# A change to a kernel

A Trainium2 kernel in raw Bass. Each change is traced through the code before it is run; then its result is given, and at the end why.

## The inputs

The reference program's inputs, by name, type and shape:

~~~text
x: float32 [128, 32, 128]
ctx_2048: float32 [128, 257, 256]
mask_BxS2_if0: int32 [128, 257]
L0_xattn_Wq: float32 [128, 1024]
L0_xattn_Wkv: float32 [256, 2048]
L0_xattn_null_kv: float32 [2, 64]
L0_xattn_Wout: float32 [1024, 128]
L0_xattn_ln_scale: float32 [128]
L0_xattn_ln_bias: float32 [128]
L0_attn_Wq: float32 [128, 128]
L0_attn_bq: float32 [128]
L0_attn_Wk: float32 [128, 128]
L0_attn_bk: float32 [128]
L0_attn_Wv: float32 [128, 128]
L0_attn_bv: float32 [128]
L0_attn_Wo: float32 [128, 128]
L0_attn_bo: float32 [128]
L0_attn_temperature: float32 []
L0_attn_landmark_idx: int32 [64]
L0_ffn_w_router: float32 [8, 128]
L0_ffn_w_up: float32 [8, 512, 128]
L0_ffn_b_up: float32 [8, 512]
L0_ffn_w_down: float32 [8, 128, 512]
L0_ffn_b_down: float32 [8, 128]
L1_xattn_W_in: float32 [128, 128]
L1_xattn_b_in: float32 [128]
L1_xattn_g_res: float32 [128]
L1_xattn_g_init: float32 [256]
L1_attn_in_proj_w: float32 [512, 128]
L1_attn_conv_weight: float32 [256, 4]
L1_attn_conv_bias: float32 [256]
L1_attn_A_log: float32 [16]
L1_attn_D: float32 [256]
L1_attn_delta_w: float32 [16, 256]
L1_attn_delta_b: float32 [16]
L1_attn_B_w: float32 [16, 256]
L1_attn_C_w: float32 [16, 256]
L1_attn_out_proj_w: float32 [128, 256]
L1_ffn_scale: float32 [128]
L1_ffn_gate_w: float32 [16, 128]
L1_ffn_gate_b: float32 [16]
L1_ffn_mlp1_w: float32 [16, 256, 128]
L1_ffn_mlp1_b: float32 [16, 256]
L1_ffn_mlp2_w: float32 [16, 128, 128]
L1_ffn_mlp2_b: float32 [16, 128]
L2_xattn_w_qkv: float32 [384, 128]
L2_xattn_w_proj: float32 [128, 128]
L2_xattn_b_proj: float32 [128]
L2_attn_ln1_w: float32 [128]
L2_attn_ln1_b: float32 [128]
L2_attn_ln2_w: float32 [128]
L2_attn_ln2_b: float32 [128]
L2_attn_Wr: float32 [128, 128]
L2_attn_Wk: float32 [128, 128]
L2_attn_Wv: float32 [128, 128]
L2_attn_Wo: float32 [128, 128]
L2_attn_decay: float32 [128]
L2_attn_u: float32 [128]
L2_attn_Wfk: float32 [512, 128]
L2_attn_Wfv: float32 [128, 512]
L2_attn_Wfr: float32 [128, 128]
L2_ffn_in_proj_w: float32 [384, 128]
L2_ffn_in_proj_b: float32 [384]
L2_ffn_out_w: float32 [128, 128]
L2_ffn_out_b: float32 [128]
L2_ffn_ln1_g: float32 [128]
L2_ffn_ln1_b: float32 [128]
L2_ffn_router_w: float32 [8, 128]
L2_ffn_router_b: float32 [8]
L2_ffn_w1: float32 [8, 128, 128]
L2_ffn_b1: float32 [8, 128]
L2_ffn_w2: float32 [8, 128, 128]
L2_ffn_b2: float32 [8, 128]
L2_ffn_ln2_g: float32 [128]
L2_ffn_ln2_b: float32 [128]
L3_xattn_W_in: float32 [128, 128]
L3_xattn_b_in: float32 [128]
L3_xattn_g_res: float32 [128]
L3_xattn_g_init: float32 [256]
L3_attn_W_qkv: float32 [384, 128]
L3_attn_W_out: float32 [128, 128]
L3_attn_b_out: float32 [128]
L3_attn_rel_emb: float32 [257, 16]
L3_ffn_W1: float32 [512, 128]
L3_ffn_b1: float32 [512]
L3_ffn_W2: float32 [128, 512]
L3_ffn_b2: float32 [128]
~~~

## The kernel

This version passes the check below. Parts that the changes do not touch are left out, as marked.

~~~python
from contextlib import ExitStack
import numpy as np
import concourse.bass as bass
from concourse import mybir
ALU = mybir.AluOpType
ACT = mybir.ActivationFunctionType
F32 = mybir.dt.float32
I32 = mybir.dt.int32
AX = mybir.AxisListType.X
ds = bass.ds
B, S, D = 128, 32, 128
TOK = B * S
P = 128
TILES = TOK // P
BT = P // S
CHUNK = 512
# ... lines 17 to 21 left out
H16 = 16
DH = 8
# ... lines 24 to 29 left out
    def __init__(self, eng, sem, base=0, per=None):
        self.eng, self.sem, self.base, self.per, self.n = eng, sem, base, per, 0
# ... lines 32 to 41 left out
    def sem(self, name):
        self.sems.append(self.nc.alloc_semaphore(name=name))
        return self.sems[-1]
# ... lines 45 to 54 left out
    def sb(name, shape, dt=F32):
        return ctx.enter_context(nc.sbuf_tensor(name, list(shape), dt))
    def ps(name, shape):
        return ctx.enter_context(nc.psum_tensor(name, list(shape), F32))
    return sb, ps
def bcast(ap, axis, n):
    ap = ap.unsqueeze(axis)
    shape = list(ap.shape)
    shape[axis] = n
    return ap.broadcast_to(shape)
def normalise(k, name, src, gain=None, bias=None, twice=False, keep=None,
# ... lines 66 to 68 left out
    with ctx:
        sb, ps = buffers(nc, ctx)
# ... lines 71 to 83 left out
        psT = ps(f"{name}_psT", [P, 2, CHUNK])
        loaded = k.sem(f"{name}_loaded")
# ... lines 86 to 93 left out
        turned = k.sem(f"{name}_turned")
        stored = k.sem(f"{name}_stored")
# ... lines 96 to 100 left out
        RUN = 4
        HALF = TC * RUN
# ... lines 103 to 261 left out
        sb, ps = buffers(nc, ctx)
# ... lines 263 to 270 left out
        xs = sb(f"{name}_xs", [P, 2, CHUNK])
# ... lines 272 to 280 left out
        mx = sb(f"{name}_mx", [P, TC])
# ... lines 282 to 289 left out
        loaded = k.sem(f"{name}_loaded")
        xs_ready = k.sem(f"{name}_xs_ready")
        logits_ready = k.sem(f"{name}_logits_ready")
        shifted = k.sem(f"{name}_shifted")
        exp_done = k.sem(f"{name}_exp_done")
# ... lines 295 to 473 left out
        sb, ps = buffers(nc, ctx)
# ... lines 475 to 481 left out
        slot = sb("dp_slot", [P, 1])
        part = sb("dp_part", [P, 1])
# ... lines 484 to 498 left out
        loaded = k.sem("dp_loaded")
# ... lines 500 to 513 left out
        stored = k.sem("dp_stored")
# ... lines 515 to 533 left out
            def _(g):
                g.memset(ones[:], 1.0).then_inc(ones_set, 1)
                g.memset(expo[:], -0.5).then_inc(ones_set, 1)
                g.wait_ge(ones_set, 2)
                g.wait_ge(meansq_ready, 1)
                g.tensor_tensor(rms[:], sumsq[:], expo[:], ALU.pow).then_inc(rms_ready, 1)
# ... lines 540 to 603 left out
        sb, ps = buffers(nc, ctx)
# ... lines 605 to 607 left out
        xs = sb(f"{name}_xs", [P, 2, CHUNK])
        patch = sb(f"{name}_patch", [P, 2, TC, D])
        psP = ps(f"{name}_psP", [P, 2, CHUNK])
        loaded = k.sem(f"{name}_loaded")
        xs_ready = k.sem(f"{name}_xs_ready")
        projected = k.sem(f"{name}_projected")
# ... lines 614 to 620 left out
            def _(sp):
                sp.dma_start(w[:], k.a[f"{prefix}_wT"]).then_inc(loaded, 16)
                sp.dma_start(b_row[:], k.a[f"{prefix}_b_in"].partition_broadcast(P)).then_inc(loaded, 16)
                sp.dma_start(g_row[:], k.a[f"{prefix}_g_init"][0:D].partition_broadcast(P)).then_inc(loaded, 16)
            @block.scalar
            def _(act):
                act.sem_inc(xs_ready, FREE)
                with act.Fori(0, CHUNKS // 2) as i:
                    for b in range(2):
                        c = i * 2 + b
                        act.wait_ge(projected, c + 1)
                        act.activation(xs[:, b, :], k.XT[:, ds(c * CHUNK, CHUNK)], ACT.Copy).then_inc(xs_ready, 1)
# ... lines 633 to 677 left out
        sb, ps = buffers(nc, ctx)
# ... lines 679 to 701 left out
        psS = ps("m_psS", [P, 4, CHUNK])
        loaded = k.sem("m_loaded")
        ones_set = k.sem("m_ones_set")
        a_ready = k.sem("m_a_ready")
        projected = k.sem("m_projected")
# ... lines 707 to 712 left out
        exp_done = k.sem("m_exp_done")
# ... lines 714 to 726 left out
            def _(sp):
                for to, name in ((w_in, "L1_attn_w_in"), (w_conv, "L1_attn_w_conv"), (b_conv, "L1_attn_b_conv"),
                                 (d_skip, "L1_attn_d_skip"), (w_dbc, "L1_attn_w_dbc"), (w_out, "L1_attn_w_out")):
                    sp.dma_start(to[:], k.a[name]).then_inc(loaded, 16)
                sp.dma_start(b_delta[:], k.a["L1_attn_delta_b"].unsqueeze(1)).then_inc(loaded, 16)
                sp.dma_start(a_log[:], k.a["L1_attn_A_log"].unsqueeze(1)).then_inc(loaded, 16)
            @block.gpsimd
            def _(g):
                g.memset(ones[:], 1.0).then_inc(ones_set, 1)
# ... lines 736 to 739 left out
                def project(j):
                    pe.wait_ge(conv_done, j * 2)
                    pe.wait_ge(gate_done, j * 2)
                    for f in range(4):
                        pe.matmul(psI[:, f], w_in[:, f], k.XT[:, ds(j * CHUNK, CHUNK)],
                                  start=True, stop=True).then_inc(projected, 1)
# ... lines 746 to 859 left out
def network(k, name, wu, bu, wd, bd=None, wg=None, ternary=False):
# ... lines 861 to 863 left out
    with ctx:
        sb, ps = buffers(nc, ctx)
# ... lines 866 to 874 left out
        xs = sb(f"{name}_xs", [P, 2, CHUNK])
# ... lines 876 to 881 left out
        loaded = k.sem(f"{name}_loaded")
# ... lines 883 to 887 left out
        xs_ready = k.sem(f"{name}_xs_ready")
# ... lines 889 to 899 left out
        with nc.Block() as block:
# ... lines 901 to 953 left out
            def _(act):
                act.wait_ge(loaded, LOADS * 16)
                with act.Fori(0, CHUNKS // 2) as i:
                    for b in range(2):
# ... lines 958 to 960 left out
                        for n in range(N):
# ... lines 962 to 964 left out
                            act.activation(relu[:, n] if gated else hT[:, b, n], psH[:, n], ACT.Relu,
                                           bias=b_up[:, n:n + 1] if bu else 0.0).then_inc(relu_done, 1)
# ... lines 967 to 1016 left out
def layer2_attn(k):
# ... lines 1018 to 1021 left out
    WAY = 2 * BC
    with ctx:
        sb, ps = buffers(nc, ctx)
# ... lines 1025 to 1031 left out
        kk = sb("r_kk", [P, WAY, S])
# ... lines 1033 to 1044 left out
        both = sb("r_both", [P, BC, S])
        mixed = sb("r_mixed", [P, CHUNK])
        psI = ps("r_psI", [P, 3, CHUNK])
        psO = ps("r_psO", [P, CHUNK])
        loaded = k.sem("r_loaded")
        w_ready = k.sem("r_w_ready")
        projected = k.sem("r_projected")
# ... lines 1052 to 1068 left out
        with nc.Block() as block:
            @block.sync
            def _(sp):
                sp.dma_start(w_rkv[:], k.a["L2_attn_w_rkv"]).then_inc(loaded, 16)
                sp.dma_start(w_out[:], k.a["L2_attn_w_out"]).then_inc(loaded, 16)
                sp.dma_start(decay[:], k.a["L2_attn_decay"].unsqueeze(1)).then_inc(loaded, 16)
                sp.dma_start(bonus[:], k.a["L2_attn_u"].unsqueeze(1)).then_inc(loaded, 16)
            @block.tensor
            def _(pe):
                pe.wait_ge(loaded, 64)
                def project(j):
                    pe.wait_ge(inputs_ready, j * 6)
                    for f in range(3):
                        pe.matmul(psI[:, f], w_rkv[:, f], k.XT[:, ds(j * CHUNK, CHUNK)],
                                  start=True, stop=True).then_inc(projected, 1)
# ... lines 1084 to 1186 left out
def layer3_attn(k):
# ... lines 1188 to 1191 left out
    G = 4
    W = TC * G * S
    with ctx:
        sb, ps = buffers(nc, ctx)
# ... lines 1196 to 1199 left out
        bias = sb("a_bias", [P, G, G * S])
        own_head = sb("a_own_head", [P, G])
        own_batch = sb("a_own_batch", [P, G])
        xs = sb("a_xs", [P, CHUNK])
        qs = sb("a_qs", [P, CHUNK])
        km = sb("a_km", [P, TC, G, P])
        vs = sb("a_vs", [P, CHUNK])
        vm = sb("a_vm", [P, TC, H16, G, DH])
        sc = sb("a_sc", [P, G, TC * G, S])
        mx = sb("a_mx", [P, G, TC * G])
        pt = sb("a_pt", [P, G, TC, G, S])
        ob = sb("a_ob", [S, TC, G, H16, DH])
        ot = sb("a_ot", [P, CHUNK])
        rows = sb("a_rows", [P, TC, D])
        psA = ps("a_psA", [P, 3, CHUNK])
        psS = ps("a_psS", [P, G, W])
        psO = ps("a_psO", [P, CHUNK])
        loaded = k.sem("a_loaded")
        xs_ready = k.sem("a_xs_ready")
# ... lines 1219 to 1221 left out
        q_ready = k.sem("a_q_ready")
        k_ready = k.sem("a_k_ready")
        v_ready = k.sem("a_v_ready")
        vm_ready = k.sem("a_vm_ready")
        scores_done = k.sem("a_scores_done")
        shifted = k.sem("a_shifted")
        exp_done = k.sem("a_exp_done")
        turned = k.sem("a_turned")
        context_done = k.sem("a_context_done")
        context_ready = k.sem("a_context_ready")
        context_turned = k.sem("a_context_turned")
# ... lines 1233 to 1238 left out
        with nc.Block() as block:
            @block.sync
            def _(sp):
                for to, name in ((w_qk, "L3_attn_w_qk"), (w_v, "L3_attn_w_v"), (w_out, "L3_attn_w_outT"),
                                 (bias, "L3_attn_bias"), (own_head, "own_head"), (own_batch, "own_batch")):
                    sp.dma_start(to[:], k.a[name]).then_inc(loaded, 16)
                sp.dma_start(b_row[:], k.a["L3_attn_b_out"].partition_broadcast(P)).then_inc(loaded, 16)
            @block.tensor
            def _(pe):
                pe.wait_ge(loaded, 16 * 7)
                def scores(i):
# ... lines 1250 to 1270 left out
                def contexts(i):
# ... lines 1272 to 1289 left out
                    for t in range(TC):
                        mm = pe.matmul(psO[:, t * P:(t + 1) * P], ot[:, t * P:(t + 1) * P], w_out[:],
                                       start=True, stop=True)
                    mm.then_inc(out_done, 1)
                scores(0)
                with pe.Fori(0, CHUNKS - 1) as i:
                    scores(i + 1)
# ... lines 1297 to 1299 left out
            def _(act):
                def inputs(i):
                    act.wait_ge(v_in, i)
                    act.activation(xs[:], k.XT[:, ds(i * CHUNK, CHUNK)], ACT.Copy).then_inc(xs_ready, 1)
                    act.wait_ge(q_in, i + 1)
                    act.wait_ge(scores_done, i * G)
                    act.activation(qs[:], psA[:, 0], ACT.Copy, scale=DH ** -0.5).then_inc(q_ready, 1)
                    act.wait_ge(v_in, i + 1)
                    act.wait_ge(vm_ready, i)
                    act.activation(vs[:], psA[:, 2], ACT.Copy).then_inc(v_ready, 1)
                def exponentials(i):
                    act.wait_ge(shifted, i + 1)
                    act.activation(sc[:], sc[:], ACT.Exp).then_inc(exp_done, 1)
                def outputs(i, tiles):
                    for t in tiles:
                        act.wait_ge(context_done, i * TC + t + 1)
                        act.activation(ob[:, t].rearrange("p b h d -> p h b d"),
                                       psO[0:S, :].rearrange("p (h b d) -> p h b d", h=H16, b=G),
                                       ACT.Copy).then_inc(context_ready, 1)
                    if TC - 1 in tiles:
                        act.wait_ge(context_turned, i + 1)
                        act.activation(ot[:], psA[:, 0], ACT.Copy).then_inc(ot_ready, 1)
                inputs(0)
                exponentials(0)
                with act.Fori(0, CHUNKS - 1) as i:
                    inputs(i + 1)
                    outputs(i, (0, 1))
                    exponentials(i + 1)
# ... lines 1328 to 1330 left out
            def _(g):
                g.wait_ge(loaded, 16 * 7)
                with g.Fori(0, CHUNKS) as i:
                    g.wait_ge(v_ready, i + 1)
                    g.wait_ge(context_done, i * TC)
                    g.nop(nofuse=True)
                    for t in range(TC):
                        val = g.tensor_tensor(vm[:, t],
                                              bcast(vs[:, t * P:(t + 1) * P].rearrange("p (h d) -> p h d", d=DH), 2, G),
                                              bcast(bcast(own_batch[:], 1, H16), 3, DH), ALU.mult)
                    val.then_inc(vm_ready, 1)
            @block.vector
            def _(v):
                v.wait_ge(loaded, 16 * 7)
                def softmax(i):
                    ln = Chain(v, link, i * LINKS, LINKS)
                    v.wait_ge(k_in, i + 1)
                    v.wait_ge(scores_done, i * G)
                    v.tensor_tensor(km[:].rearrange("p t q j -> p q t j"),
                                    bcast(psA[:, 1].rearrange("p (t j) -> p t j", t=TC), 1, G),
                                    bcast(bcast(own_head[:], 2, TC), 3, P), ALU.mult).then_inc(k_ready, 1)
                    for r in range(G):
                        v.wait_ge(scores_done, i * G + r + 1)
                        v.tensor_tensor(sc[:, r].rearrange("p (t q) j -> p t (q j)", t=TC),
                                        psS[:, r].rearrange("p (t c) -> p t c", t=TC), bcast(bias[:, r], 1, TC),
                                        ALU.add).then_inc(scores_read[r], 1)
                    v.wait_ge(scores_read[G - 1], i + 1)
                    ln(v.tensor_reduce(mx[:], sc[:], AX, ALU.max))
                    v.tensor_tensor(sc[:], sc[:], bcast(mx[:], 3, S), ALU.subtract).then_inc(shifted, 1)
                    v.wait_ge(exp_done, i + 1)
                    ln(v.tensor_reduce(mx[:], sc[:], AX, ALU.add))
                    ln(v.reciprocal(mx[:], mx[:]))
                    ln(v.tensor_tensor(sc[:], sc[:], bcast(mx[:], 3, S), ALU.mult))
                    v.wait_ge(context_done, i * TC)
                    v.transpose(pt[:].rearrange("p r t q i -> p (r t q i)"),
                                sc[:].rearrange("p r w j -> p (r w j)")).then_inc(turned, 1)
                    v.wait_ge(turned, i + 1)
                    ln.done()
                def add(i):
                    v.wait_ge(out_done, i + 1)
                    v.tensor_tensor(rows[:], psO[:].rearrange("p (t d) -> p t d", t=TC), bcast(b_row[:], 1, TC),
# ... lines 1372 to 1380 left out
def project(k, name, w_name, b_name, dest):
    nc = k.nc
    ctx = Stage(k)
    with ctx:
        sb, ps = buffers(nc, ctx)
        w = sb(f"{name}_w", [P, D])
        b_row = sb(f"{name}_b_row", [P, D])
        xs = sb(f"{name}_xs", [P, 2, CHUNK])
        rows = sb(f"{name}_rows", [P, 2, TC, D])
        psP = ps(f"{name}_psP", [P, 2, CHUNK])
        loaded = k.sem(f"{name}_loaded")
        xs_ready = k.sem(f"{name}_xs_ready")
        projected = k.sem(f"{name}_projected")
# ... lines 1394 to 1396 left out
        with nc.Block() as block:
            @block.sync
            def _(sp):
                sp.dma_start(w[:], k.a[w_name]).then_inc(loaded, 16)
                sp.dma_start(b_row[:], k.a[b_name].partition_broadcast(P)).then_inc(loaded, 16)
            @block.scalar
            def _(act):
                with act.Fori(0, CHUNKS // 2) as i:
                    for b in range(2):
                        c = i * 2 + b
                        act.wait_ge(projected, c + 1)
                        act.activation(xs[:, b, :], k.XT[:, ds(c * CHUNK, CHUNK)], ACT.Copy).then_inc(xs_ready, 1)
            @block.tensor
            def _(pe):
                pe.sem_inc(projected, FREE)
                pe.wait_ge(loaded, 32)
                with pe.Fori(0, CHUNKS // 2) as i:
                    for b in range(2):
                        c = i * 2 + b
                        pe.wait_ge(xs_ready, c + 1)
                        pe.wait_ge(added, c + 1)
                        for t in range(TC):
                            mm = pe.matmul(psP[:, b, t * P:(t + 1) * P], xs[:, b, t * P:(t + 1) * P], w[:],
                                           start=True, stop=True)
                        mm.then_inc(projected, 1)
            @block.vector
            def _(v):
                v.sem_inc(added, FREE)
                with v.Fori(0, CHUNKS // 2) as i:
                    for b in range(2):
                        c = i * 2 + b
                        v.wait_ge(projected, c + 1 + FREE)
                        v.wait_ge(added, c + 1)
                        v.tensor_tensor(rows[:, b], psP[:, b].rearrange("p (t d) -> p t d", t=TC),
                                        bcast(b_row[:], 1, TC), ALU.add).then_inc(summed, 1)
                        v.wait_ge(summed, c + 1)
                        at = dest[:, ds(c * CHUNK, CHUNK)]
                        v.tensor_tensor(at, at, rows[:, b].rearrange("p t d -> p (t d)"), ALU.add).then_inc(added, 1)
def batch_attention(k):
# ... lines 1436 to 1442 stand in the diff
        b_q = sb("b_b_q", [P, 1])
# ... lines 1444 to 1472 stand in the diff
        max_done = k.sem("b_max_done")
        shifted = k.sem("b_shifted")
        exp_done = k.sem("b_exp_done")
# ... lines 1476 to 1484 stand in the diff
            def _(sp):
                sp.dma_start(w_qkv[:], k.a["L2_ffn_w_qkv"]).then_inc(loaded, 16)
                sp.dma_start(b_q[:], k.a["L2_ffn_in_proj_b"][0:D].unsqueeze(1)).then_inc(loaded, 16)
# ... lines 1488 to 1652 stand in the diff
    batch_attention(k)
    project(k, "bp", "L2_ffn_out_wT", "L2_ffn_out_b", k.H)
    normalise(k, "n2g", k.H, gain="L2_ffn_ln1_g", bias="L2_ffn_ln1_b", keep=k.H, whole=True)
    mixture(k, "f2", 8, 1, k.H, "assign", "L2_ffn_wr", "L2_ffn_router_b", "L2_ffn_wu", "L2_ffn_bu", "L2_ffn_wd",
            "L2_ffn_b2")
    normalise(k, "n2h", k.H, gain="L2_ffn_ln2_g", bias="L2_ffn_ln2_b", add_to=k.X)
def layer2_xattn(k):
    nc = k.nc
    normalise(k, "n2x", k.X)
    ctx = Stage(k)
    G = 4
    GROUPS = BC // G
    NG = B // G
    NK = KEYS + S
    TAIL = S + 1
    KT = 3
    Q_AT, K_AT, OUT_AT = 9, 10, 3
    with ctx:
        sb, ps = buffers(nc, ctx)
        w_qk = sb("x_w_qk", [P, 2, D])
        w_v = sb("x_w_v", [P, D])
        w_proj = sb("x_w_proj", [P, D])
        b_row = sb("x_b_row", [P, D])
        own_head = sb("x_own_head", [P, G])
        ones = sb("x_ones", [P, S])
        klast = sb("x_klast", [P, B])
        xs = sb("x_xs", [P, 2, CHUNK])
        qs = sb("x_qs", [P, CHUNK])
        qm = sb("x_qm", [P, 2, BC, G, S])
        kc = sb("x_kc", [P, 2, G, NK])
        kown = sb("x_kown", [P, 2, BC, S])
        vc = sb("x_vc", [P, 2, G, 2, P])
        vt = sb("x_vt", [P, 2, G, P])
        sc = sb("x_sc", [P, 2, G, NK])
        mx = sb("x_mx", [P, 2, G])
        pt = sb("x_pt", [P, 2, KT, CHUNK])
        om = sb("x_om", [P, 2, G, S])
        nd = sb("x_nd", [P, 2, 2, P])
        rec = sb("x_rec", [P, 2, P])
        ot = sb("x_ot", [P, 2, P])
        psA = ps("x_psA", [P, CHUNK])
        psS = ps("x_psS", [P, G, CHUNK])
        psT = ps("x_psT", [P, 2, CHUNK])
        psO = ps("x_psO", [P, 2, P])
        loaded = k.sem("x_loaded")
        cleared = k.sem("x_cleared")
        kc_loaded = [k.sem(f"x_kc{n}_loaded") for n in range(2)]
        vc_loaded = [k.sem(f"x_vc{n}_loaded") for n in range(2)]
        xs_ready = k.sem("x_xs_ready")
        q_in = k.sem("x_q_in")
        k_in = k.sem("x_k_in")
        q_ready = k.sem("x_q_ready")
# ... lines 1705 to 1710 left out
        scores_done = k.sem("x_scores_done")
        negated = k.sem("x_negated")
        exp_done = k.sem("x_exp_done")
        turned = k.sem("x_turned")
        turn_read = [k.sem(f"x_turn{t}_read") for t in range(KT)]
        context_done = k.sem("x_context_done")
        masked = k.sem("x_masked")
        picked = k.sem("x_picked")
        inverted = k.sem("x_inverted")
# ... lines 1720 to 1723 left out
        with nc.Block() as block:
            @block.sync
            def _(sp):
                for to, name in ((w_qk, "L2_xattn_w_qk"), (w_v, "L2_xattn_w_v"), (w_proj, "L2_xattn_w_projT"),
                                 (own_head, "own_head")):
# ... lines 1729 to 1732 left out
                sp.wait_ge(cleared, 2)
                def load(m, slot, fresh):
                    if not fresh:
                        sp.wait_ge(scores_done, (m - 1) * G * 2)
                        sp.nop(nofuse=True)
                    sp.dma_start(kc[:, slot, :, 0:2 * P],
                                 k.a["ctxT"][ds(m * G, G), 0:P, 0:2 * P].rearrange("b c n -> c b n"))\
                        .then_inc(kc_loaded[slot], 16)
                    if not fresh:
                        sp.wait_ge(context_done, (m - 1) * G)
                        sp.nop(nofuse=True)
                    for j in range(2):
                        sp.dma_start(vc[:, slot, :, j, :],
                                     k.a["ctx"][ds(m * G, G), j * P:(j + 1) * P, P:2 * P].rearrange("b n c -> n b c"))\
                            .then_inc(vc_loaded[slot], 16)
                    sp.dma_start(vt[S:TAIL, slot], k.a["ctx_last"][ds(m * G, G), P:2 * P].unsqueeze(0))\
                        .then_inc(vc_loaded[slot], 16)
# ... lines 1750 to 1755 left out
            def _(g):
                g.memset(vt[:], 0.0).then_inc(cleared, 1)
                g.memset(pt[:], 0.0).then_inc(cleared, 1)
                g.wait_ge(loaded, LOADS * 16)
                def keys(m, slot, h, j, pair):
                    g.wait_ge(kc_loaded[slot], (pair + 1) * 16)
                    g.nop(nofuse=True)
                    g.tensor_copy(kc[:, slot, :, 2 * P:NK - 1], kown[:, h, j * G:(j + 1) * G])
                    g.tensor_copy(kc[:, slot, :, NK - 1], klast[:, ds(m * G, G)]).then_inc(klast_ready, 1)
                def bias(i):
                    at = k.X[:, ds(i * CHUNK, CHUNK)].rearrange("p (t d) -> p t d", t=TC)
                    g.tensor_tensor(at, at, bcast(b_row[:], 1, TC), ALU.add).then_inc(bias_added, 1)
                def normal(m, slot, early):
                    g.wait_ge(inverted, m + 1)
                    if not early:
                        g.wait_ge(out_done, m - 1)
                    g.nop(nofuse=True)
                    g.tensor_tensor(ot[:, slot], nd[:, slot, 0], rec[:, slot], ALU.mult).then_inc(ot_ready, 1)
                def chunk(i, h, first, last):
                    bias(i)
                    for q in range(GROUPS):
# ... lines 1777 to 1779 left out
                        if q < GROUPS - 1:
                            keys(m + 1, (q + 1) % 2, h, q + 1, i * 2 + (q + 1) // 2)
                        elif not last:
                            g.wait_ge(kself_ready, i + 2)
                            keys(m + 1, 0, 1 - h, 0, i * 2 + 2)
                g.wait_ge(kself_ready, 1)
                keys(0, 0, 0, 0, 0)
# ... lines 1787 to 1793 left out
            def _(pe):
                pe.wait_ge(loaded, LOADS * 16)
                def queries(i, h):
                    pe.wait_ge(xs_ready, i + 1)
                    pe.matmul(psA[:], w_qk[:, 0], xs[:, h], start=True, stop=True).then_inc(q_in, 1)
                def keys(i, h):
                    pe.wait_ge(q_ready, i + 1)
                    pe.matmul(psA[:], w_qk[:, 1], xs[:, h], start=True, stop=True).then_inc(k_in, 1)
                def values(h, q):
                    for j in range(G):
                        at = (q * G + j) * S
                        mm = pe.matmul(psA[0:S, j * P:(j + 1) * P], xs[:, h, at:at + S], w_v[:],
                                       start=True, stop=True)
                    mm.then_inc(vself_in, 1)
                def scores(i, h, b, first):
# ... lines 1809 to 1822 left out
                def turn(n, c, t):
# ... lines 1824 to 1834 left out
                def contexts(i, n, c, first):
# ... lines 1836 to 1844 left out
                    for which in range(2):
                        for t in range(KT):
                            for r in range(G):
                                if which == 1:
                                    val = ones[:]
                                elif t < 2:
                                    val = vc[:, q % 2, c % G, t, r * S:(r + 1) * S]
                                else:
                                    val = vt[:, q % 2, c % G, r * S:(r + 1) * S]
# ... lines 1854 to 1907 left out
            def _(act):
                act.wait_ge(loaded, LOADS * 16)
                act.wait_ge(cleared, 2)
                def tokens(i, h, first):
                    if not first:
                        act.wait_ge(vself_in, (i - 1) * GROUPS)
                    act.activation(xs[:, h], k.XT[:, ds(i * CHUNK, CHUNK)], ACT.Copy).then_inc(xs_ready, 1)
                def queries(i):
                    act.wait_ge(q_in, i + 1)
                    act.wait_ge(qm_ready, i)
                    act.activation(qs[:], psA[:], ACT.Copy, scale=DH ** -0.5).then_inc(q_ready, 1)
                def keys(i, h, first):
                    act.wait_ge(k_in, i + 1)
                    if not first:
                        act.wait_ge(klast_ready, (i - 1) * GROUPS)
                    act.activation(kown[:, h].rearrange("p b j -> p (b j)"), psA[:], ACT.Copy).then_inc(kself_ready, 1)
                def values(i, q, first):
                    m = i * GROUPS + q
                    act.wait_ge(vself_in, m + 1)
                    if not (first and q < 2):
                        act.wait_ge(context_done, (m - 1) * G)
                    act.activation(vt[0:S, q % 2].rearrange("p b c -> p (b c)"), psA[0:S, :],
                                   ACT.Copy).then_inc(vself_ready, 1)
# ... lines 1931 to 1937 left out
                def exponentials(n, b, rows, first):
                    for r in rows:
                        act.wait_ge(negated, n * 2 + r // 2 + 1)
                        if r == 0 and not (first and b < 2):
                            act.wait_ge(turned, (n - 1) * KT)
                        act.activation(sc[:, b % 2, r], psS[:, r, 0:NK], ACT.Exp,
                                       bias=mx[:, b % 2, r:r + 1]).then_inc(exp_done, 1)
# ... lines 1945 to 1971 left out
            def _(v):
                v.wait_ge(loaded, LOADS * 16)
                v.wait_ge(cleared, 2)
                def queries(i, h, first):
                    v.wait_ge(q_ready, i + 1)
                    if not first:
                        v.wait_ge(scores_done, (i - 1) * BC * 2)
                    v.tensor_tensor(qm[:, h].rearrange("p b q i -> p q b i"),
                                    bcast(qs[:].rearrange("p (b i) -> p b i", b=BC), 1, G),
                                    bcast(bcast(own_head[:], 2, BC), 3, S), ALU.mult).then_inc(qm_ready, 1)
                def maxima(n, b):
                    for half in range(2):
                        v.wait_ge(scores_done, n * 2 + half + 1)
                        two = mx[:, b % 2, half * 2:half * 2 + 2]
                        v.tensor_reduce(two, psS[:, half * 2:half * 2 + 2, 0:NK], AX, ALU.max, negate=True)\
                            .then_inc(negated, 1)
# ... lines 1988 to 2037 left out
def layer0_attn(k):
    nc = k.nc
    normalise(k, "n0a", k.X)
    G = 4
    V = DH + 1
# ... lines 2043 to 2052 left out
def kernel_matrices(k, q_dram, k_dram, r_dram):
    nc = k.nc
    G = 4
    V = DH + 1
    LINKS = 3
    ctx = Stage(k)
    with ctx:
        sb, ps = buffers(nc, ctx)
# ... lines 2061 to 2065 left out
        own_head = sb("l_own_head", [P, G])
# ... lines 2067 to 2069 left out
        xs = sb("l_xs", [P, CHUNK])
        kk = sb("l_kk", [P, 2, CHUNK])
# ... lines 2072 to 2075 left out
        norm = sb("l_norm", [P, TC, 2, H16])
        dist = sb("l_dist", [P, 2, G, TC * G, S])
        turn = sb("l_turn", [P, G, TC * G, S])
        vm = sb("l_vm", [P, TC, H16, G, V])
        rb = sb("l_rb", [S, 2, G, H16, V])
        psA = ps("l_psA", [P, 2, CHUNK])
        psS = ps("l_psS", [P, G, CHUNK])
        psR = ps("l_psR", [P, 2, CHUNK])
        loaded = k.sem("l_loaded")
        consts_set = k.sem("l_consts_set")
        xs_ready = k.sem("l_xs_ready")
# ... lines 2087 to 2093 left out
        scores_done = k.sem("l_scores_done")
        scores_read = [k.sem(f"l_scores{r}_read") for r in range(G)]
        dist_ready = k.sem("l_dist_ready")
        exp_done = k.sem("l_exp_done")
        turned = k.sem("l_turned")
# ... lines 2099 to 2138 left out
                def project(i):
                    pe.wait_ge(xs_ready, i + 1)
                    for f in range(4):
                        if f < 2:
                            pe.wait_ge(tok_read, i * TC)
                        else:
                            pe.wait_ge(in_read, i * 4 + f - 1)
                        pe.matmul(psA[:, f % 2], w_kq[:, f], xs[:], start=True, stop=True).then_inc(in_done, 1)
# ... lines 2147 to 2208 left out
                def exponentials(i):
                    for m in range(2):
                        act.wait_ge(dist_ready, i * 2 + m + 1)
                        act.activation(dist[:, m], dist[:, m], ACT.Exp, scale=ninv[:]).then_inc(exp_done, 1)
# ... lines 2213 to 2289 left out
def landmark_solve(k, k_dram, r_dram, y_dram, REG, NL, J):
    nc = k.nc
    V = DH + 1
    RUN = 4
    ctx = Stage(k)
    with ctx:
        sb, ps = buffers(nc, ctx)
# ... lines 2297 to 2312 left out
        ROWS = 8
        loaded = k.sem("s_loaded")
# ... lines 2315 to 2318 left out
        stored = k.sem("s_stored")
# ... lines 2320 to 2400 left out
    G = 4
    V = DH + 1
# ... lines 2403 to 2405 left out
        sb, ps = buffers(nc, ctx)
# ... lines 2407 to 2409 left out
        pt = sb("y_pt", [P, G, TC, G, S])
        yy = sb("y_yy", [P, TC, H16, V])
        ym = sb("y_ym", [P, TC, H16, G, V])
        rec = sb("y_rec", [S, H16, G])
        ob = sb("y_ob", [S, TC, G, H16, DH])
        ot = sb("y_ot", [P, CHUNK])
        rows = sb("y_rows", [P, TC, D])
        psO = ps("y_psO", [P, 2, 2, CHUNK])
        psT = ps("y_psT", [P, CHUNK])
        psP = ps("y_psP", [P, CHUNK])
        loaded = k.sem("y_loaded")
# ... lines 2421 to 2423 left out
        context_done = k.sem("y_context_done")
        context_ready = k.sem("y_context_ready")
        context_turned = k.sem("y_context_turned")
# ... lines 2427 to 2496 left out
            def _(act):
                with act.Fori(0, CHUNKS) as i:
                    act.wait_ge(context_turned, i + 1)
                    act.activation(ot[:], psT[:], ACT.Copy).then_inc(ot_ready, 1)
# ... lines 2501 to 2531 left out
        sb, ps = buffers(nc, ctx)
# ... lines 2533 to 2542 left out
def context_weights(k, w, w256_dram, nv_dram):
    nc = k.nc
    DK = 64
    ctx = Stage(k)
    with ctx:
        sb, ps = buffers(nc, ctx)
# ... lines 2549 to 2557 left out
        loaded = k.sem("d_loaded")
        filled = k.sem("d_filled")
        taken = k.sem("d_taken")
        stored = k.sem("d_stored")
# ... lines 2562 to 2631 left out
def context_attention(k, w, w256_dram, nv_dram, att):
    nc = k.nc
    G = 4
# ... lines 2635 to 2638 left out
    NK = KEYS + 1
# ... lines 2640 to 2644 left out
        sb, ps = buffers(nc, ctx)
# ... lines 2646 to 2651 left out
        sc = sb("c_sc", [P, 2, G, NK])
        nm = sb("c_nm", [P, 2, G])
        mx = sb("c_mx", [P, 2, G])
# ... lines 2655 to 2657 left out
        pt = sb("c_pt", [P, 2, 2, CHUNK])
# ... lines 2659 to 2663 left out
        psS = ps("c_psS", [P, G, CHUNK])
        psT = ps("c_psT", [P, 2, CHUNK])
        psO = ps("c_psO", [P, CHUNK])
# ... lines 2667 to 2676 left out
        scores_done = k.sem("c_scores_done")
# ... lines 2678 to 2680 left out
        exp_done = k.sem("c_exp_done")
# ... lines 2682 to 2684 left out
        turned = [k.sem(f"c_turned{t}") for t in range(2)]
        pt_ready = [k.sem(f"c_pt{t}_ready") for t in range(2)]
        context_done = k.sem("c_context_done")
# ... lines 2688 to 2855 left out
                        def queries(j):
                            if filling:
                                pe.wait_ge(q_read, before + j)
                                if j == 5 and not (first and b == 2):
                                    pe.wait_ge(out_read, i * 2 + b // BT)
                                pe.nop(nofuse=True)
                                fill(psQ, i * 2 + b // BT + 1, j)
# ... lines 2863 to 2906 left out
                def context(i, b, half):
                    n = i * NB + b - 2
                    act.wait_ge(context_done, n * 2 + half + 1)
                    act.activation(ot[:, half, :, (b - 2) % BT], psO[:].rearrange("p (h i) -> p h i", i=S),
                                   ACT.Copy).then_inc(ot_ready, 1)
# ... lines 2912 to 3001 left out
        def sb(name, shape, dt=F32):
            return ctx.enter_context(nc.sbuf_tensor(name, list(shape), dt))
        k.X = sb("X", [P, TOK])
        k.XT = sb("XT", [P, TOK])
        k.ident = sb("ident", [P, P])
# ... lines 3007 to 3010 left out
            def _(sp):
                sp.dma_start(k.X[:].rearrange("p (t d) -> p t d", t=TILES),
                             args["x"].rearrange("(t p) d -> p t d", p=P)).then_inc(x_in, 16)
                sp.dma_start(k.ident[:], args["ident"]).then_inc(x_in, 16)
                sp.wait_ge(x_in, 32)
# ... lines 3016 to 3023 left out
            def _(sp):
                sp.dma_start(out.rearrange("(t p) d -> p t d", p=P),
                             k.X[:].rearrange("p (t d) -> p t d", t=TILES)).then_inc(x_out, 16)
                sp.wait_ge(x_out, 16)
# ... lines 3028 to 3116 left out
    part = np.arange(P)
# ... lines 3118 to 3138 left out
~~~

## The check

Each version is built for the chip and then run in the instruction-level simulator with its race detector on. The run must end, and the outputs must be finite and agree with the reference within bounds. A version can fail by a data race, a semaphore race, a deadlock, NaN or inf, wrong values, a read of memory that it has not written, or a refusal by the build. The simulator fills memory that was never written with NaN and refuses most reads of bytes that still belong to an earlier tile. The race detector takes semaphore waits and drains, with what follows from them, as order. Queue order serves between TensorE's matmuls and transposes, except in the row-tile case below; on another engine it does not order a compute instruction's write after an earlier compute instruction's read, whatever the distance. It also counts as data races, when nothing orders them, two engines on one PSUM bank and 32-partition quadrant, reads included; two matmuls from different row tiles of one tiling mode into one bank and quadrant; and two Pool instructions in which different Q7 cores both read or both write the same 16 partitions, the cores being counted from each operand's start partition. A wait on an engine's compute instruction covers its earlier compute instructions. Most reads of SBUF or PSUM bytes last written under another tensor's name are refused, padding included.

## Change 1, to the kernel above

~~~diff
--- before.py
+++ after.py
@@ -1436,7 +1436,8 @@
     nc = k.nc
     ctx = Stage(k)
     G = 4
-    V = DH + 1
+    VS = 4
+    HALF = H16 // 2
     with ctx:
         sb, ps = buffers(nc, ctx)
         w_qkv = sb("b_w_qkv", [P, 3, D])
@@ -1444,29 +1445,31 @@
         b_k = sb("b_b_k", [P, 1])
         b_v = sb("b_b_v", [P, D])
         own_head = sb("b_own_head", [P, G])
-        xs = sb("b_xs", [P, P])
-        qs = sb("b_qs", [P, P])
-        km = sb("b_km", [P, G, P])
+        xs = sb("b_xs", [P, 2, P])
+        qs = sb("b_qs", [P, 2, P])
+        kk = sb("b_kk", [P, P])
+        km = sb("b_km", [P, 2, G, P])
         vs = sb("b_vs", [P, P])
-        va = sb("b_va", [P, H16, V])
+        vm = sb("b_vm", [P, VS, G, G * (S + DH)])
+        om = sb("b_om", [P, G * (S + DH)])
         mx = sb("b_mx", [P, H16])
-        sc = sb("b_sc", [P, H16, P])
+        sc = sb("b_sc", [P, 2, H16, P])
         pt = sb("b_pt", [P, H16, P])
-        rec = sb("b_rec", [P, H16])
-        ob = sb("b_ob", [P, H16, DH])
+        rec = sb("b_rec", [P, P])
         psA = ps("b_psA", [P, CHUNK])
         psS = ps("b_psS", [P, G, CHUNK])
         psT = ps("b_psT", [P, 2, CHUNK])
-        psO = ps("b_psO", [P, CHUNK])
-        O = psO[:, 0:H16 * V].rearrange("p (h d) -> p h d", d=V)
-        OT = psO[:, 256:256 + P]
+        psO = ps("b_psO", [P, 2, P])
         XTpos = k.XT[:].rearrange("p (b l) -> p l b", l=S)
+        S16 = psS[:].rearrange("p r (q j) -> p (r q) j", q=G)
         loaded = k.sem("b_loaded")
+        cleared = k.sem("b_cleared")
         consts_set = k.sem("b_consts_set")
         xs_ready = k.sem("b_xs_ready")
-        qkv_in = k.sem("b_qkv_in")
+        projected = k.sem("b_projected")
         q_ready = k.sem("b_q_ready")
         k_ready = k.sem("b_k_ready")
+        km_ready = k.sem("b_km_ready")
         v_taken = k.sem("b_v_taken")
         v_ready = k.sem("b_v_ready")
         scores_done = k.sem("b_scores_done")
@@ -1476,9 +1479,7 @@
         turned = k.sem("b_turned")
         pt_ready = k.sem("b_pt_ready")
         context_done = k.sem("b_context_done")
-        rec_ready = k.sem("b_rec_ready")
-        context_ready = k.sem("b_context_ready")
-        context_turned = k.sem("b_context_turned")
+        inverted = k.sem("b_inverted")
         stored = k.sem("b_stored")
         with nc.Block() as block:
             @block.sync
@@ -1488,165 +1489,176 @@
                 sp.dma_start(b_k[:], k.a["L2_ffn_in_proj_b"][D:2 * D].unsqueeze(1)).then_inc(loaded, 16)
                 sp.dma_start(b_v[:], k.a["L2_ffn_in_proj_b"][2 * D:].partition_broadcast(P)).then_inc(loaded, 16)
                 sp.dma_start(own_head[:], k.a["own_head"]).then_inc(loaded, 16)
+            @block.gpsimd
+            def _(g):
+                def tokens(s, slot, fresh):
+                    if not fresh:
+                        g.wait_ge(projected, s - 1)
+                        g.nop(nofuse=True)
+                    g.tensor_copy(xs[:, slot].unsqueeze(1), XTpos[:, ds(s, 1), :]).then_inc(xs_ready, 1)
+                def keys(s, slot):
+                    g.wait_ge(k_ready, s + 1)
+                    g.nop(nofuse=True)
+                    g.tensor_tensor(km[:, slot], bcast(kk[:], 1, G), bcast(own_head[:], 2, P), ALU.mult)\
+                        .then_inc(km_ready, 1)
+                def values(s, slot):
+                    g.wait_ge(v_taken, s + 1)
+                    g.nop(nofuse=True)
+                    g.tensor_tensor(vm[:, slot].rearrange("p r (q x) -> p r q x", x=S + DH)[:, :, :, 0:DH],
+                                    vs[:].rearrange("p (r q d) -> p r q d", q=G, d=DH),
+                                    b_v[:].rearrange("p (r q d) -> p r q d", q=G, d=DH), ALU.add).then_inc(v_ready, 1)
+                tokens(0, 0, True)
+                tokens(1, 1, True)
+                g.memset(om[:], 0.0).then_inc(cleared, 1)
+                g.memset(vm[:], 0.0).then_inc(cleared, 1)
+                g.wait_ge(loaded, 80)
+                g.wait_ge(cleared, 2)
+                for s in range(2):
+                    keys(s, s)
+                    values(s, s)
+                with g.Fori(0, S // VS - 1) as i:
+                    for b in range(VS):
+                        tokens(i * VS + b + 2, b % 2, False)
+                        keys(i * VS + b + 2, b % 2)
+                        values(i * VS + b + 2, (b + 2) % VS)
+                for b in range(2):
+                    tokens(S - 2 + b, b, False)
+                    keys(S - 2 + b, b)
+                    values(S - 2 + b, VS - 2 + b)
             @block.tensor
             def _(pe):
                 pe.wait_ge(loaded, 80)
-                def project(s):
+                pe.wait_ge(consts_set, 2)
+                def project(s, slot, fresh):
                     pe.wait_ge(xs_ready, s + 1)
-                    pe.wait_ge(q_ready, s)
-                    pe.wait_ge(k_ready, s)
-                    pe.wait_ge(v_taken, s)
-                    pe.matmul(psA[:, 0:P], w_qkv[:, 0], xs[:], start=True, stop=True)
-                    pe.matmul(psA[:, P:2 * P], w_qkv[:, 1], xs[:], start=True, stop=True)
-                    pe.matmul(psA[:, 2 * P:3 * P], xs[:], w_qkv[:, 2], start=True, stop=True).then_inc(qkv_in, 1)
-                def scores(s):
+                    if not fresh:
+                        pe.wait_ge(v_taken, s)
+                    pe.nop(nofuse=True)
+                    pe.matmul(psA[:, 0:P], w_qkv[:, 0], xs[:, slot], start=True, stop=True)
+                    pe.matmul(psA[:, P:2 * P], w_qkv[:, 1], xs[:, slot], start=True, stop=True)
+                    pe.matmul(psA[:, 2 * P:3 * P], xs[:, slot], w_qkv[:, 2], start=True, stop=True)\
+                        .then_inc(projected, 1)
+                def scores(s, slot, fresh):
                     pe.wait_ge(q_ready, s + 1)
-                    pe.wait_ge(k_ready, s + 1)
-                    pe.wait_ge(shifted, s)
+                    pe.wait_ge(km_ready, s + 1)
+                    if not fresh:
+                        pe.wait_ge(shifted, s * 2)
+                    pe.nop(nofuse=True)
                     for r in range(G):
-                        mm = pe.matmul(psS[:, r], qs[r * S:(r + 1) * S, :],
-                                       km[r * S:(r + 1) * S].rearrange("p q j -> p (q j)"), start=True, stop=True)
+                        mm = pe.matmul(psS[:, r], qs[r * S:(r + 1) * S, slot, :],
+                                       km[r * S:(r + 1) * S, slot].rearrange("p q j -> p (q j)"), start=True, stop=True)
                     mm.then_inc(scores_done, 1)
-                def turn_context(s):
-                    pe.wait_ge(context_ready, s + 1)
-                    pe.transpose(OT, ob[:].rearrange("p h d -> p (h d)"), k.ident[:]).then_inc(context_turned, 1)
-                def context(s):
-                    pe.wait_ge(exp_done, s + 1)
+                def turn(s, slot, fresh):
                     for r in range(G):
-                        pe.wait_ge(pt_ready, s * G + r + 1)
+                        if r % 2 == 0:
+                            pe.wait_ge(exp_done, s * 2 + r // 2 + 1)
+                        if not (fresh and r < 2):
+                            pe.wait_ge(pt_ready, s * G + r - 1)
+                        pe.nop(nofuse=True)
                         for q in range(G):
-                            mm = pe.transpose(psT[:, r % 2, q * P:(q + 1) * P], sc[:, r * G + q], k.ident[:])
+                            mm = pe.transpose(psT[:, r % 2, q * P:(q + 1) * P], sc[:, slot, r * G + q], k.ident[:])
                         mm.then_inc(turned, 1)
+                def context(s, slot, fresh):
                     pe.wait_ge(v_ready, s + 1)
-                    pe.wait_ge(stored, s)
-                    for h in range(H16):
-                        if h % G == 0:
-                            pe.wait_ge(pt_ready, s * G + h // G + 1 + 2)
-                        mm = pe.matmul(O[:, h], pt[:, h], va[:, h], start=True, stop=True)
+                    pe.wait_ge(pt_ready, (s + 1) * G)
+                    if not fresh:
+                        pe.wait_ge(stored, s)
+                    pe.nop(nofuse=True)
+                    for which in range(2):
+                        for q in range(G):
+                            for r in range(G):
+                                val = vm[:, slot, r, q * S:(q + 1) * S] if which == 0 else om[:, q * S:(q + 1) * S]
+                                mm = pe.matmul(psO[r * S:(r + 1) * S, which], val, pt[:, r * G + q],
+                                               start=(q == 0), stop=(q == G - 1))
                     mm.then_inc(context_done, 1)
-                project(0)
-                scores(0)
-                project(1)
-                scores(1)
-                project(2)
-                context(0)
-                with pe.Fori(0, S - 3) as i:
-                    scores(i + 2)
-                    turn_context(i)
-                    project(i + 3)
-                    context(i + 1)
-                scores(S - 1)
-                turn_context(S - 3)
-                context(S - 2)
-                turn_context(S - 2)
-                context(S - 1)
-                turn_context(S - 1)
+                def position(s, b, fresh, more):
+                    scores(s, b % 2, fresh and b == 0)
+                    if more:
+                        project(s + 2, b % 2, False)
+                    if not (fresh and b == 0):
+                        turn(s - 1, (b - 1) % 2, fresh and b == 1)
+                        context(s - 1, (b - 1) % VS, fresh and b == 1)
+                project(0, 0, True)
+                project(1, 1, False)
+                for b in range(VS):
+                    position(b, b, True, True)
+                with pe.Fori(1, S // VS - 1) as i:
+                    for b in range(VS):
+                        position(i * VS + b, b, False, True)
+                for b in range(VS):
+                    position(S - VS + b, b, False, b < VS - 2)
+                turn(S - 1, 1, False)
+                context(S - 1, VS - 1, False)
             @block.scalar
             def _(act):
-                act.sem_inc(pt_ready, 2)
+                act.wait_ge(loaded, 80)
                 act.wait_ge(consts_set, 2)
-                def take(s):
-                    act.wait_ge(qkv_in, s)
-                    act.activation(xs[:], XTpos[:, ds(s, 1), :].rearrange("p l b -> p (l b)"),
-                                   ACT.Copy).then_inc(xs_ready, 1)
-                def queries(s):
-                    act.wait_ge(qkv_in, s + 1)
-                    act.wait_ge(scores_done, s)
-                    act.activation(qs[:], psA[:, 0:P], ACT.Identity, scale=DH ** -0.5,
+                def queries(s, slot, fresh):
+                    act.wait_ge(projected, s + 1)
+                    act.activation(qs[:, slot], psA[:, 0:P], ACT.Identity, scale=DH ** -0.5,
                                    bias=b_q[:]).then_inc(q_ready, 1)
-                def exponentials(s):
-                    act.wait_ge(shifted, s + 1)
-                    act.activation(sc[:], sc[:], ACT.Exp).then_inc(exp_done, 1)
+                    if not fresh:
+                        act.wait_ge(km_ready, s)
+                        act.wait_ge(v_ready, s)
+                    act.activation(kk[:], psA[:, P:2 * P], ACT.Identity, bias=b_k[:]).then_inc(k_ready, 1)
+                    act.activation(vs[:], psA[:, 2 * P:3 * P], ACT.Copy).then_inc(v_taken, 1)
                 def turn(s):
                     for r in range(G):
                         act.wait_ge(turned, s * G + r + 1)
-                        if r == 0:
-                            act.wait_ge(context_done, s)
                         act.activation(pt[:, r * G:(r + 1) * G].rearrange("p h t -> p (h t)"), psT[:, r % 2],
                                        ACT.Copy).then_inc(pt_ready, 1)
-                def store(s):
-                    act.wait_ge(context_turned, s + 1)
-                    act.activation(XTpos[:, ds(s, 1), :].rearrange("p l b -> p (l b)"), OT,
-                                   ACT.Copy).then_inc(stored, 1)
-                take(0)
-                queries(0)
-                take(1)
-                queries(1)
-                exponentials(0)
-                take(2)
-                queries(2)
-                turn(0)
-                exponentials(1)
-                with act.Fori(0, S - 3) as i:
-                    take(i + 3)
-                    store(i)
-                    queries(i + 3)
-                    turn(i + 1)
-                    exponentials(i + 2)
-                store(S - 3)
-                turn(S - 2)
-                exponentials(S - 1)
-                store(S - 2)
+                def exponentials(s, slot):
+                    for half in range(2):
+                        act.wait_ge(shifted, s * 2 + half + 1)
+                        part = sc[:, slot, half * HALF:(half + 1) * HALF]
+                        act.activation(part, part, ACT.Exp).then_inc(exp_done, 1)
+                def position(s, b, fresh, more):
+                    if not (fresh and b == 0):
+                        turn(s - 1)
+                    if more:
+                        queries(s + 2, b % 2, False)
+                    exponentials(s, b % 2)
+                queries(0, 0, True)
+                queries(1, 1, False)
+                position(0, 0, True, True)
+                position(1, 1, True, True)
+                with act.Fori(1, S // 2 - 1) as i:
+                    for b in range(2):
+                        position(i * 2 + b, b, False, True)
+                position(S - 2, 0, False, False)
+                position(S - 1, 1, False, False)
                 turn(S - 1)
-                store(S - 1)
             @block.vector
             def _(v):
                 v.wait_ge(loaded, 80)
-                v.memset(va[:], 1.0).then_inc(consts_set, 1)
+                v.wait_ge(cleared, 1)
+                v.memset(om[:].rearrange("p (q x) -> p q x", x=S + DH)[:, :, 0:DH], 1.0).then_inc(consts_set, 1)
                 v.tensor_scalar(b_q[:], b_q[:], DH ** -0.5, None, ALU.mult).then_inc(consts_set, 1)
-                v.wait_ge(consts_set, 2)
-                def keys(s):
-                    v.wait_ge(q_ready, s + 1)
-                    v.wait_ge(scores_done, s)
-                    for q in range(G):
-                        key = v.tensor_scalar(km[:, q], psA[:, P:2 * P], b_k[:, 0:1], own_head[:, q:q + 1],
-                                              ALU.add, ALU.mult)
-                    key.then_inc(k_ready, 1)
                 def maxima(s):
                     v.wait_ge(scores_done, s + 1)
                     v.tensor_reduce(mx[:], S16, AX, ALU.max).then_inc(max_done, 1)
-                def shift(s):
+                def shift(s, slot):
                     v.wait_ge(max_done, s + 1)
-                    v.wait_ge(turned, s * G)
-                    v.tensor_tensor(sc[:], S16, bcast(mx[:], 2, P), ALU.subtract).then_inc(shifted, 1)
-                def take(s):
-                    v.wait_ge(v_ready, s)
-                    v.tensor_tensor(vs[:], psA[:, 2 * P:3 * P], b_v[:], ALU.add).then_inc(v_taken, 1)
-                def values(s):
-                    v.wait_ge(v_taken, s + 1)
-                    v.wait_ge(context_done, s)
-                    v.tensor_copy(va[:, :, 0:DH], vs[:].rearrange("p (h d) -> p h d", d=DH)).then_inc(v_ready, 1)
+                    for half in range(2):
+                        part = slice(half * HALF, (half + 1) * HALF)
+                        v.tensor_tensor(sc[:, slot, part], S16[:, part], bcast(mx[:, part], 2, P), ALU.subtract)\
+                            .then_inc(shifted, 1)
                 def norm(s):
                     v.wait_ge(context_done, s + 1)
-                    v.reciprocal(rec[:], O[:, :, DH]).then_inc(rec_ready, 1)
-                    v.wait_ge(rec_ready, s + 1)
-                    v.wait_ge(context_turned, s)
-                    v.tensor_tensor(ob[:], O[:, :, 0:DH], bcast(rec[:], 2, DH), ALU.mult).then_inc(context_ready, 1)
-                S16 = psS[:].rearrange("p r (q j) -> p (r q) j", q=G)
-                keys(0)
-                take(0)
-                maxima(0)
-                keys(1)
-                shift(0)
-                values(0)
-                take(1)
-                maxima(1)
-                keys(2)
-                shift(1)
-                with v.Fori(0, S - 3) as i:
-                    norm(i)
-                    values(i + 1)
-                    take(i + 2)
-                    maxima(i + 2)
-                    keys(i + 3)
-                    shift(i + 2)
-                norm(S - 3)
-                values(S - 2)
-                take(S - 1)
-                maxima(S - 1)
-                shift(S - 1)
-                norm(S - 2)
-                values(S - 1)
+                    v.reciprocal(rec[:], psO[:, 1]).then_inc(inverted, 1)
+                    v.wait_ge(inverted, s + 1)
+                    v.tensor_tensor(XTpos[:, ds(s, 1), :], psO[:, 0].unsqueeze(1), rec[:].unsqueeze(1), ALU.mult)\
+                        .then_inc(stored, 1)
+                def position(s, b, fresh):
+                    maxima(s)
+                    shift(s, b % 2)
+                    if not (fresh and b == 0):
+                        norm(s - 1)
+                position(0, 0, True)
+                position(1, 1, True)
+                with v.Fori(1, S // 2) as i:
+                    for b in range(2):
+                        position(i * 2 + b, b, False)
                 norm(S - 1)
 def layer2_ffn(k):
     normalise(k, "n2f", k.X, keep=k.H)
~~~

### Trace

1. The hunks, in order.
   - Names: `V` goes; `VS = 4` and `HALF = 8` come in.
   - Buffers: `xs`, `qs`, `km` and `sc` get two slots. `kk`, `vm` (4 slots of [4, 160]) and `om` ([P, 160]) are new. `va` and `ob` go. `rec` becomes [P, P] and `psO` [P, 2, P].
   - Semaphores: `cleared`, `projected`, `km_ready` and `inverted` are new. `qkv_in`, `rec_ready`, `context_ready` and `context_turned` go.
   - Pool block: new, with token copies, masked keys and values.
   - PE: position loop; contexts come out already transposed into `psO`.
   - ACT: takes q, k and v, copies turned scores to `pt`, and runs exponentials in halves.
   - DVE: maxima, shift in halves, and the norm straight into `XTpos`.

2. Space. PSUM holds `psA` 1 bank, `psS` 4, `psT` 2 and `psO` 1 KiB, so eight banks at most. The stage's SBUF is about 45 KiB, of which `sc` is 16 KiB and `vm` 10 KiB. The 16 KiB X and XT strips leave wide room under 208 KiB.

3. Does the 40-wide packing give the right matrix? Block q is nonzero at columns 40q to 40q+7, and the window is `q * S:(q + 1) * S`.
   - The windows 0-31, 32-63, 64-95 and 96-127 hold blocks 0-7, 40-47, 80-87 and 120-127. Each holds only its own block, at offset 8q.
   - Row r*32 + 8q + d of `psO` therefore receives head r*G+q, element d, matching `"p (r q d) -> p r q d"`.
   - `om` gives that head's key sum on the same 8 rows, so every row of `psO[:, 1]` is a positive sum. The division and layout agree with the old transpose of `ob`.

4. Do the accumulation flags damage each other in one bank? For each r, `start=(q == 0)` clears the bank only in quadrant r, as the Trainium skill's PSUM page states. The four r groups are in four quadrants. The `which == 1` starts come after all `which == 0` groups are finished, and only bits are cleared, not data. K is 128 throughout, so all these matmuls share one row tile. In `scores` row tile r always writes bank r. Closed.

5. First writers.
   - `om`: Pool memsets all of it; DVE writes the ones after `v.wait_ge(cleared, 1)`. Both increments of `cleared` come from Pool in issue order, `om` first, so count 1 means `om`.
   - PE waits `consts_set` 2 before any read of `om`.
   - `vm`: zeroed, then `g.wait_ge(cleared, 2)` before `values`; PE reads after `v_ready`.
   - `b_q` is scaled under `consts_set`, for which ACT waits. Five loads give 80, and PE, ACT, DVE and Pool's keys and values all wait for it.

6. `xs`: `tokens(s)` waits `projected >= s - 1`, meaning project(s-2) has finished. tokens(2) into slot 0 waits 1; tokens(31) into slot 1 waits 30. The loop passes slot `b % 2` for s = 4i+b+2, which has the right parity.

7. `psA`: project(s) waits `v_taken >= s`. The `vs` copy is the last of three ACT reads, and its completion covers the other two. project(1) waits 1, project(31) waits 31.

8. `qs`, `km` and `vm` reuse: no direct wait on the PE reader is printed, so is it implied?
   - queries(s) waits `projected >= s + 1`. PE issues scores(s-2) just before project(s) in position(s-2), and a wait covers earlier PE work. `qs` is free.
   - `km`: keys(s) waits `k_ready`, which follows that same project(s).
   - `vm`: values(4) overwrites slot 0, last read by context(0). context(0) is in position(1), ahead of project(4) in position(2). The chain project(4), queries(4), `v_taken` 5 carries that order. values(31) against context(27): position(28) against project(31) in position(29). Closed.

9. `kk` and `vs`: before queries(s) rewrites them it waits `km_ready >= s` and `v_ready >= s`, both Pool readers of s-1. queries(1) waits 1 and 1; queries(31) waits 31 and 31.

10. `psS` and `mx`: scores(s) waits `shifted >= 2s`, both halves of shift(s-1), which come after maxima(s-1). maxima(s) writes `mx` after `scores_done >= s + 1`, and scores(s) itself followed shift(s-1). The same-engine write after read is thus closed by semaphores rather than by queue order.

11. `sc`: shift(2) rewrites slot 0, read by turn(0). DVE's norm(0) in position(1) has waited `context_done >= 1`, and context(0) follows turn(0) on PE. In general norm(s-2) precedes shift(s). PE's turn reads heads 0-7 after `exp_done` 2s+1 and the rest after 2s+2.

12. `psT` and `pt`: `pt_ready >= s * G + r - 1` is the copy of the bank's previous use; for s=1, r=0 it is 3, that is copy r=2 of s=0. The removed `sem_inc(pt_ready, 2)` has its bias taken out of every count. `pt` is rewritten in ACT's turn(s) after `turned`, whose transposes follow context(s-1) on PE. context(s) waits 4(s+1).

13. `psO` and `rec`: context(s) waits `stored >= s`, so both DVE reads of s-1 and the read of `rec` are over. The next reciprocal waits for context(s), and the multiply waits `inverted >= s + 1`. That multiply has one PSUM and one SBUF input, which is legal. Pool touches no PSUM.

14. `XT`: Pool now reads column s while DVE writes column s-k, with step 32, so the bytes are disjoint. For the same s, tokens(s) precedes project(s), scores(s), context(s) and `stored`. Different columns interleave without sharing a word, so only a bounding-range overlap test would object.

15. Deadlock? At s=0: tokens 0 and 1, project(0), queries(0), keys and values 0, project(1), queries(1). Then scores(0), tokens(2), project(2).
    - Middle position s: PE project(s+2) needs `v_taken` s+2 from queries(s+1) in ACT position(s-1), and tokens(s+2) after values(s+1) on Pool, which needs the same.
    - ACT turn(s-1) needs PE turn(s-1), which needs exponentials(s-1) from the previous ACT position. exponentials(s) needs shift(s), after norm(s-2), hence context(s-2) in PE position(s-1). All edges point backward.
    - Trip counts: PE 0-3, 4-27, 28-31; ACT 0, 1, 2-29, 30, 31; DVE 0, 1, 2-31, then norm(31); Pool 0, 1, 2-29, 30, 31. Projections end at 31 (`b < VS - 2`), queries at 31.

16. No fault stands. The riskiest new access is Pool's rewrite of `vm` slots read by PE with no wait of its own; `g.wait_ge(v_taken, s + 1)` closes it through project(s). The remaining doubt is strided interleaving in `XT` and builder details not printed. The forecast is a pass.

Verdict before the run: it passes the check (chance of passing: 85 in 100).

### Result

The version passed the check.

## Why change 1 passed

A near version failed with a data race:

~~~text
PsumBankConflict: PSUM bank conflict (core 0): Activation READ(b_psA) and the earlier DVE READ(b_psA) both use PSUM bank 0, partitions 0-31, and nothing orders them: the earlier instruction is DVE instruction #5084 and engine Activation is only synchronized with DVE instructions through #5083.
Prior Instruction I-27955 : DVE TensorTensor wait:S[b_projected]>=1 out=[dt.float32@b_vm_set:[[2560, 128], [40, 16], [1, 8]]] in=[dt.float32@b_psA_set+256:[[512, 128], [1, 128]], dt.float32@b_b_v_set:[[128, 128], [1, 128]]] op=AluOpType.add  update:S[b_v_ready]++1
[cut]
~~~

From that version to this one (the hunks that bear on the fault; 2 others are left out):

~~~diff
--- before.py
+++ after.py
@@ -1500,16 +1502,28 @@
                     g.tensor_tensor(km[:, slot], bcast(kk[:], 1, G), bcast(own_head[:], 2, P), ALU.mult)\
                         .then_inc(km_ready, 1)
+                def values(s, slot):
+                    g.wait_ge(v_taken, s + 1)
+                    g.nop(nofuse=True)
+                    g.tensor_tensor(vm[:, slot].rearrange("p r (q x) -> p r q x", x=S + DH)[:, :, :, 0:DH],
+                                    vs[:].rearrange("p (r q d) -> p r q d", q=G, d=DH),
+                                    b_v[:].rearrange("p (r q d) -> p r q d", q=G, d=DH), ALU.add).then_inc(v_ready, 1)
                 tokens(0, 0, True)
                 tokens(1, 1, True)
+                g.memset(om[:], 0.0).then_inc(cleared, 1)
                 g.memset(vm[:], 0.0).then_inc(cleared, 1)
-                g.memset(om[:], 0.0).then_inc(cleared, 1)
                 g.wait_ge(loaded, 80)
-                keys(0, 0)
-                keys(1, 1)
-                with g.Fori(0, (S - 2) // 2) as i:
-                    for b in range(2):
-                        s = i * 2 + b
-                        tokens(s + 2, b, False)
-                        keys(s + 2, b)
+                g.wait_ge(cleared, 2)
+                for s in range(2):
+                    keys(s, s)
+                    values(s, s)
+                with g.Fori(0, S // VS - 1) as i:
+                    for b in range(VS):
+                        tokens(i * VS + b + 2, b % 2, False)
+                        keys(i * VS + b + 2, b % 2)
+                        values(i * VS + b + 2, (b + 2) % VS)
+                for b in range(2):
+                    tokens(S - 2 + b, b, False)
+                    keys(S - 2 + b, b)
+                    values(S - 2 + b, VS - 2 + b)
             @block.tensor
             def _(pe):
@@ -1519,7 +1533,5 @@
                     pe.wait_ge(xs_ready, s + 1)
                     if not fresh:
-                        pe.wait_ge(q_ready, s)
-                        pe.wait_ge(k_ready, s)
-                        pe.wait_ge(v_ready, s)
+                        pe.wait_ge(v_taken, s)
                     pe.nop(nofuse=True)
                     pe.matmul(psA[:, 0:P], w_qkv[:, 0], xs[:, slot], start=True, stop=True)
@@ -1588,5 +1600,7 @@
                     if not fresh:
                         act.wait_ge(km_ready, s)
+                        act.wait_ge(v_ready, s)
                     act.activation(kk[:], psA[:, P:2 * P], ACT.Identity, bias=b_k[:]).then_inc(k_ready, 1)
+                    act.activation(vs[:], psA[:, 2 * P:3 * P], ACT.Copy).then_inc(v_taken, 1)
                 def turn(s):
                     for r in range(G):
@@ -1618,12 +1632,7 @@
             def _(v):
                 v.wait_ge(loaded, 80)
-                v.wait_ge(cleared, 2)
+                v.wait_ge(cleared, 1)
                 v.memset(om[:].rearrange("p (q x) -> p q x", x=S + DH)[:, :, 0:DH], 1.0).then_inc(consts_set, 1)
                 v.tensor_scalar(b_q[:], b_q[:], DH ** -0.5, None, ALU.mult).then_inc(consts_set, 1)
-                def values(s, slot):
-                    v.wait_ge(projected, s + 1)
-                    v.tensor_tensor(vm[:, slot].rearrange("p r (q x) -> p r q x", x=S + DH)[:, :, :, 0:DH],
-                                    psA[:, 2 * P:3 * P].rearrange("p (r q d) -> p r q d", q=G, d=DH),
-                                    b_v[:].rearrange("p (r q d) -> p r q d", q=G, d=DH), ALU.add).then_inc(v_ready, 1)
                 def maxima(s):
                     v.wait_ge(scores_done, s + 1)
@@ -1641,20 +1650,14 @@
                     v.tensor_tensor(XTpos[:, ds(s, 1), :], psO[:, 0].unsqueeze(1), rec[:].unsqueeze(1), ALU.mult)\
                         .then_inc(stored, 1)
-                def position(s, b, fresh, more):
+                def position(s, b, fresh):
                     maxima(s)
                     shift(s, b % 2)
-                    if more:
-                        values(s + 2, (b + 2) % VS)
                     if not (fresh and b == 0):
                         norm(s - 1)
-                values(0, 0)
-                values(1, 1)
-                for b in range(VS):
-                    position(b, b, True, True)
-                with v.Fori(1, S // VS - 1) as i:
-                    for b in range(VS):
-                        position(i * VS + b, b, False, True)
-                for b in range(VS):
-                    position(S - VS + b, b, False, b < VS - 2)
+                position(0, 0, True)
+                position(1, 1, True)
+                with v.Fori(1, S // 2) as i:
+                    for b in range(2):
+                        position(i * 2 + b, b, False)
                 norm(S - 1)
 def layer2_ffn(k):
~~~

The version passed. The easiest break was `psA`: q, k and v all lie in its one bank, and in the near version two engines read it. The removed DVE `values` waited `v.wait_ge(projected, s + 1)`, the wait that ACT's `queries(s)` also uses, so nothing ordered the two reads.

The message names I-27955, a DVE TensorTensor reading `b_psA_set+256` under `b_projected` >= 1, which is `values(0)`. The ACT instruction is cut; it is likely one of the reads in `queries(0)`.

Here `act.activation(vs[:], psA[:, 2 * P:3 * P], ACT.Copy)` makes ACT the sole reader. Pool adds `b_v` to `vs`, both in SBUF, and DVE's `position` calls no `values`. PE rewrites the bank only after `pe.wait_ge(v_taken, s)`, the last of the three ACT reads.

The rule is in the message and in the Trainium skill's PSUM page: ScalarE and VectorE may not use one bank and 32-partition quadrant at once, reads included, even at disjoint columns. That page measured such overlapping reads as a hardware error with wrong data; the near version on a chip is not run. In the kernel before the change ACT `queries` and DVE `keys` and `take` also read `psA`; `keys(s)` waited `q_ready`, and `take` followed `keys` on DVE.

The trace in hindsight. The forecast was right. Step 7 decided it, by finding that all three reads of `psA` are ACT's and that `v_taken` covers them. It asked only about the rewrite by PE, though, and never whether two engines read the bank together, the fault the near version shows; step 16 named the `vm` slots as the riskiest access instead. The room claimed in step 2 rests on allocations that are left out. The pass settles, for the simulator, the doubt in steps 14 and 16 about interleaved columns of `XT`, and the trip counts of step 15.

To carry over. When work on a PSUM bank moves between engines, list every engine that reads the bank and check that a wait orders each pair of different engines, reads at disjoint columns included.
